# Rebalancing the sorted graph path: the gather/dense split of layer 0, rows pre-split into high and low halves, and where the one-hot stores live

A Trainium2 kernel in Tile, reviewed for correctness before it was run.

## The reference

~~~python
import numpy as np
import jax
import jax.numpy as jnp
def _softmax(x, axis=-1):
    return jax.nn.softmax(x, axis=axis)
def _gelu(x):
    return jax.nn.gelu(x, approximate=True)
def _silu(x):
    return jax.nn.silu(x)
def _sigmoid(x):
    return jax.nn.sigmoid(x)
def _layernorm(x, axis=-1, eps=1e-05):
    m = jnp.mean(x, axis=axis, keepdims=True)
    v = jnp.var(x, axis=axis, keepdims=True)
    return (x - m) / jnp.sqrt(v + eps)
def _scatter_add(tgt, idx, src, axis=0):
    return tgt.at[idx].add(src)
def _segment_sum(src, seg, n):
    return jax.ops.segment_sum(src, seg, n)
kernel_name = 'mk_gnn_resnorm_d1_gnn_r16_9d0d69'
def setup_inputs(seed: int=0):
    np.random.seed(seed)
    _w = jnp.asarray
    def _rec_inputs():
        import jax
        import jax.numpy as jnp
        _gk = jax.random.key(seed)
        x = -0.0003713 + 1 * jax.random.normal(jax.random.fold_in(_gk, 1), (6250, 256), jnp.float32)
        src = jax.random.randint(jax.random.fold_in(_gk, 2), (100000,), 0, 6250, jnp.int32)
        dst = jax.random.randint(jax.random.fold_in(_gk, 3), (100000,), 0, 6250, jnp.int32)
        _o = jnp.argsort(dst, stable=True)
        src = src[_o]
        dst = dst[_o]
        return (x, src, dst)
    x, src, dst = _rec_inputs()
    def _L0_gnn_setup():
        import jax, jax.numpy as jnp
        import numpy as np
        N_NODES = 3125
        def _gcn_layer(h_in, W, b, src, dst, norm_edge, n_nodes):
            h = h_in @ W
            msg = h[src] * norm_edge[:, None]
            agg = jax.ops.segment_sum(msg, dst, num_segments=n_nodes)
            return agg + b
        key = jax.random.key(seed)
        ks = jax.random.split(key, 8)
        n, c_in, c_out = (N_NODES, 256, 256)
        hid = 2 * c_out
        E = 50000
        x = jax.random.normal(ks[0], (n, c_in), dtype=jnp.float32)
        edge_index = jax.random.randint(ks[1], (2, E), 0, n, dtype=jnp.int64)
        def glorot(k, fan_in, fan_out):
            s = jnp.sqrt(6.0 / (fan_in + fan_out)).astype(jnp.float32)
            return jax.random.uniform(k, (fan_in, fan_out), jnp.float32, -s, s)
        return {'x': x, 'edge_index': edge_index, 'W1': glorot(ks[2], c_in, hid), 'b1': jnp.zeros((hid,), jnp.float32), 'W2': glorot(ks[3], hid, hid), 'b2': jnp.zeros((hid,), jnp.float32), 'W3': glorot(ks[4], hid, c_out), 'b3': jnp.zeros((c_out,), jnp.float32)}
    _L0_gnn_all = _L0_gnn_setup()
    _L0_gnn_in = {k: v for k, v in _L0_gnn_all.items() if k in ('W1', 'b1', 'W2', 'b2', 'W3', 'b3')}
    del _L0_gnn_all
    return {'x': x, 'src': src, 'dst': dst, 'L0_gnn_W1': _L0_gnn_in['W1'], 'L0_gnn_b1': _L0_gnn_in['b1'], 'L0_gnn_W2': _L0_gnn_in['W2'], 'L0_gnn_b2': _L0_gnn_in['b2'], 'L0_gnn_W3': _L0_gnn_in['W3'], 'L0_gnn_b3': _L0_gnn_in['b3']}
def reference(x, src, dst, L0_gnn_W1, L0_gnn_b1, L0_gnn_W2, L0_gnn_b2, L0_gnn_W3, L0_gnn_b3):
    import jax
    import jax.numpy as jnp
    def _L0_gnn_ref(x, edge_index, W1, b1, W2, b2, W3, b3):
        import jax, jax.numpy as jnp
        import numpy as np
        N_NODES = 3125
        def _gcn_layer(h_in, W, b, src, dst, norm_edge, n_nodes):
            h = h_in @ W
            msg = h[src] * norm_edge[:, None]
            agg = jax.ops.segment_sum(msg, dst, num_segments=n_nodes)
            return agg + b
        n = x.shape[0]
        loops = jnp.arange(n, dtype=edge_index.dtype)
        src = jnp.concatenate([edge_index[0], loops])
        dst = jnp.concatenate([edge_index[1], loops])
        deg = jax.ops.segment_sum(jnp.ones_like(dst, dtype=x.dtype), dst, num_segments=n)
        dinv = jnp.where(deg > 0, jax.lax.rsqrt(deg), 0.0)
        norm_edge = dinv[src] * dinv[dst]
        h = x
        for W, b in ((W1, b1), (W2, b2), (W3, b3)):
            h = jax.nn.relu(_gcn_layer(h, W, b, src, dst, norm_edge, n))
        return h
    edge_index = jnp.stack([src, dst])
    x = _layernorm(x + _L0_gnn_ref(x, edge_index, L0_gnn_W1, L0_gnn_b1, L0_gnn_W2, L0_gnn_b2, L0_gnn_W3, L0_gnn_b3), axis=-1)
    return x
_drawn_inputs = setup_inputs
def setup_inputs(seed=0):
    import zlib
    import numpy as np
    out = dict(_drawn_inputs(seed))
    spreads = {'L0_gnn_b1': (0.0, 0.267), 'L0_gnn_b2': (0.0, 0.1), 'L0_gnn_b3': (0.0, 0.1)}
    factors = {'L0_gnn_W1': 8.0}
    for name, (base, spread) in spreads.items():
        noise = np.random.default_rng([zlib.crc32(name.encode()), seed]).standard_normal(out[name].shape)
        drawn = base * np.exp(spread * noise) if base else spread * noise
        out[name] = jnp.asarray(drawn.astype(out[name].dtype))
    for name, factor in factors.items():
        out[name] = (out[name] * factor).astype(out[name].dtype)
    return out
~~~

## The kernel before

This version passed the check below.

Parts that the change does not touch are left out, as marked.

~~~python
from collections import deque
from contextlib import ExitStack
import concourse.bass as bass
import concourse.tile as tile
from concourse import mybir
from concourse.bass import ds
from concourse.masks import make_identity
from concourse._compat import with_exitstack
F32 = mybir.dt.float32
F32R = mybir.dt.float32r
BF16 = mybir.dt.bfloat16
I32 = mybir.dt.int32
U8 = mybir.dt.uint8
AF = mybir.ActivationFunctionType
ALU = mybir.AluOpType
DVE = mybir.EngineType.DVE
SP = mybir.EngineType.SP
POOL = mybir.EngineType.Pool
ACT = mybir.EngineType.Activation
P = 128
EPS = 1e-5
Q = 125
KF = 16
CAP = KF * P
GRP = 10
SOON = 2
LATE = 6
HOTS = 4
PIECE = 5
SPLIT = ((0, 0, 5), (1, 2, 8), (3, 4, 9))
SPLIT_ROWS = (10, 7, 11)
LOANED = 4
RETURN = 6
SHORT = 6
COPIED = 3
ALONE_COPIED = 3
SPARE = 1
COUNTING = 3
FEW = 24
BOTH_FROM = (28, 50, 50)
BOTH_LAG = 5
TEAM = 3
TEAMS = 4
HOME = 19
MANY = 29
ALONE = 2
G = 5
GB = Q // G
WIDE = 5
EVEN = Q // 16 * 16
def by_rows(queue, tile_rows, dram_rows, store=False):
    for s in (slice(0, EVEN), slice(EVEN, Q)):
        if store:
            queue.dma_start(out=dram_rows[s], in_=tile_rows[s])
        else:
            queue.dma_start(out=tile_rows[s], in_=dram_rows[s])
@with_exitstack
def general_path(ctx: ExitStack, tc: tile.TileContext, x, flat, wts, load_w3, room, out):
    nc = tc.nc
    w1_sb, w2_sb, w3_sb, b1, b2_sb, b3 = wts
    N, C = x.shape
    HID = w1_sb.shape[2]
    EC = flat.shape[1]
    E = flat.shape[0] * EC
    NB = (N + P - 1) // P
    NPAD = NB * P
    NBIN = NB + 1
    LAST = N - (NB - 1) * P
    NCH = (E + NB * (P - 1)) // P
    NST = NCH + 2
    KC = C // P
    KH = HID // P
    const = ctx.enter_context(tc.tile_pool(name="const", bufs=1))
    dram = ctx.enter_context(tc.tile_pool(name="dram", bufs=1, space=bass.MemoryType.DRAM))
    table0 = dram.tile([NPAD, C], F32, name="table0")
    table1 = dram.tile([NPAD, HID], F32, name="table1")
    table2 = dram.tile([NPAD, C], F32, name="table2")
    binned = dram.tile([P * NST, 1], I32, name="binned")
    b1_sb = const.tile([P, HID], F32, name="b1_sb")
    nc.scalar.dma_start(out=b1_sb, in_=bass.AP(tensor=b1.tensor, offset=b1.offset, ap=[[0, P], [1, HID]]))
    b3_sb = const.tile([P, C], F32, name="b3_sb")
    nc.scalar.dma_start(out=b3_sb, in_=bass.AP(tensor=b3.tensor, offset=b3.offset, ap=[[0, P], [1, C]]))
    agg = const.tile([P, NB, HID], F32, name="agg")
    dinv = const.tile([P, NB], F32, name="dinv")
    ident = const.tile([P, P], F32, name="ident")
    make_identity(nc, ident)
    cols_i = const.tile([P, P], I32, name="cols_i")
    nc.gpsimd.iota(cols_i, pattern=[[1, P]], base=0, channel_multiplier=0)
    cols = const.tile([P, P], F32, name="cols")
    nc.vector.tensor_copy(cols, cols_i)
    ones = const.tile([P, P], F32, name="ones")
    nc.vector.memset(ones, 1.0)
    sidx = const.tile([P, NST], I32, name="sidx")
    dlo = const.tile([P, NST], F32, name="dlo")
    blk_of = const.tile([1, NST], I32, name="blk_of")
    with tc.tile_pool(name="edges", bufs=1) as ep, \
            tc.tile_pool(name="scan", bufs=1) as sp, \
            tc.tile_pool(name="xin", bufs=4) as xp, \
            tc.tile_pool(name="ps_small", bufs=1, space=bass.MemoryType.PSUM) as pss:
        both = room[:, :2 * EC].bitcast(I32).rearrange("p (c t) -> p c t", t=2)
        nc.sync.dma_start(out=both, in_=flat)
        src_i = ep.tile([P, EC], I32, name="src_i", tag="e1")
        nc.vector.tensor_copy(src_i, both[:, :, 0])
        dst_i = ep.tile([P, EC], I32, name="dst_i", tag="e0")
        nc.vector.tensor_copy(dst_i, both[:, :, 1])
        pad = ep.tile([P, NST], I32, name="pad", tag="g0")
        nc.gpsimd.memset(pad, N * 256 + P)
        nc.sync.dma_start(out=binned.rearrange("(p g) o -> p (g o)", p=P), in_=pad)
        upper = ep.tile([P, P], F32, name="upper")
        part_i = ep.tile([P, 1], I32, name="part_i")
        nc.gpsimd.iota(part_i, pattern=[[0, 1]], base=0, channel_multiplier=1)
        part = ep.tile([P, 1], F32, name="part")
        nc.vector.tensor_copy(part, part_i)
        nc.vector.tensor_scalar(upper, cols, part, None, op0=ALU.is_gt)
        upper_eq = ep.tile([P, P], F32, name="upper_eq")
        nc.vector.tensor_scalar(upper_eq, cols, part, None, op0=ALU.is_ge)
        blk_i = ep.tile([P, EC], I32, name="blk_i", tag="e2")
# ... lines 118 to 124 left out
        cnt = ep.tile([P, NBIN], F32, name="cnt")
        for b in range(NBIN):
            eq = sp.tile([P, EC], BF16, name="eq")
            nc.vector.tensor_scalar(eq, blk, float(b), None, op0=ALU.is_equal, op1=ALU.add,
                                    accum_out=cnt[:, b:b + 1])
        tot_ps = pss.tile([P, NBIN], F32, name="tot_ps")
        nc.tensor.matmul(tot_ps, lhsT=ones, rhs=cnt, start=True, stop=True)
        tot_i = ep.tile([P, NBIN], I32, name="tot_i")
        nc.vector.tensor_scalar(tot_i, tot_ps, float(P - 1), None, op0=ALU.add)
        nch_i = ep.tile([P, NBIN], I32, name="nch_i")
        nc.vector.tensor_single_scalar(nch_i, tot_i, 7, op=ALU.logical_shift_right)
        nch = ep.tile([P, NBIN], F32, name="nch")
        nc.vector.tensor_copy(nch, nch_i)
        end = ep.tile([P, NBIN], F32, name="end")
        nc.vector.tensor_tensor_scan(end, ones[:, :NBIN], nch, 0.0, op0=ALU.mult, op1=ALU.add)
        first = ep.tile([P, NBIN], F32, name="first")
        nc.vector.tensor_sub(first, end, nch)
        before_ps = pss.tile([P, NBIN], F32, name="before_ps")
        nc.tensor.matmul(before_ps, lhsT=upper, rhs=cnt, start=True, stop=True)
        base = ep.tile([P, NBIN], F32, name="base")
        nc.vector.tensor_scalar(base, first, float(P), -1.0, op0=ALU.mult, op1=ALU.add)
        off = ep.tile([P, NBIN], F32, name="off")
# ... lines 147 to 149 left out
        for b in range(NBIN):
            mask = sp.tile([P, EC], I32, name="mask")
            nc.vector.tensor_scalar(mask, blk, float(b), None, op0=ALU.is_equal)
            rank = sp.tile([P, EC], F32, name="rank")
            nc.vector.tensor_tensor_scan(rank, ones[:, 0:1].to_broadcast([P, EC]), mask, off[:, b:b + 1], op0=ALU.mult, op1=ALU.add)
            nc.vector.copy_predicated(pos, mask, rank)
        pos_i = ep.tile([P, EC], I32, name="pos_i", tag="e0")
        nc.vector.tensor_copy(pos_i, pos)
        chunk_i = ep.tile([P, EC], I32, name="chunk_i", tag="e1")
        nc.vector.tensor_single_scalar(chunk_i, pos_i, 7, op=ALU.logical_shift_right)
        row_i = ep.tile([P, EC], I32, name="row_i", tag="e2")
# ... lines 161 to 169 left out
        totc_ps = pss.tile([NB, 1], F32, name="totc_ps")
        nc.tensor.matmul(totc_ps, lhsT=cnt[:, :NB], rhs=ones[:, 0:1], start=True, stop=True)
        totc_i = ep.tile([NB, 1], I32, name="totc_i")
        nc.vector.tensor_scalar(totc_i, totc_ps, float(P - 1), None, op0=ALU.add)
        nchc_i = ep.tile([NB, 1], I32, name="nchc_i")
        nc.vector.tensor_single_scalar(nchc_i, totc_i, 7, op=ALU.logical_shift_right)
        nchc = ep.tile([NB, 1], F32, name="nchc")
        nc.vector.tensor_copy(nchc, nchc_i)
        endc_ps = pss.tile([NB, 1], F32, name="endc_ps")
        nc.tensor.matmul(endc_ps, lhsT=upper_eq[:NB, :NB], rhs=nchc, start=True, stop=True)
        endc = ep.tile([NB, 1], F32, name="endc")
        nc.vector.tensor_copy(endc, endc_ps)
        chunk_no = ep.tile([NB, NST], I32, name="chunk_no", tag="g1")
        nc.gpsimd.iota(chunk_no, pattern=[[1, NST]], base=0, channel_multiplier=0)
        ended = ep.tile([NB, NST], F32, name="ended")
        nc.vector.tensor_scalar(ended, chunk_no, endc, None, op0=ALU.is_ge)
        for c0 in range(0, NST, 512):
            c1 = min(NST, c0 + 512)
            bo_ps = pss.tile([1, 512], F32, name="bo_ps")
            nc.tensor.matmul(bo_ps[:, :c1 - c0], lhsT=ones[:NB, 0:1], rhs=ended[:, c0:c1], start=True, stop=True)
            nc.vector.tensor_scalar(blk_of[:, c0:c1], bo_ps[:, :c1 - c0], float(NB - 1), None, op0=ALU.min)
        J = max(j for j in range(1, 25) if EC % j == 0)
        cols_b = ep.tile([P, P], BF16, name="cols_b")
        nc.vector.tensor_copy(cols_b, cols)
        lo_b = ep.tile([P, EC], BF16, name="lo_b")
        nc.vector.tensor_copy(lo_b, lo_i)
        blk_b = ep.tile([P, EC], BF16, name="blk_b")
        nc.vector.tensor_copy(blk_b, blk)
        deg_ps = pss.tile([P, NB], F32, name="deg_ps")
# ... lines 199 to 210 left out
        deg = ep.tile([P, NB], F32, name="deg")
        nc.vector.tensor_scalar(deg, deg_ps, 1.0, None, op0=ALU.add)
        root = ep.tile([P, NB], F32, name="root")
        nc.scalar.activation(root, deg, AF.Sqrt)
        nc.vector.reciprocal(dinv, root)
        real = ep.tile([P, 1], F32, name="real")
        nc.vector.tensor_scalar(real, part, float(LAST), None, op0=ALU.is_lt)
        nc.vector.tensor_mul(dinv[:, NB - 1:NB], dinv[:, NB - 1:NB], real)
        for b in range(NB):
            n = min(P, N - b * P)
            x_t = xp.tile([P, C], F32, name="x_t")
# ... lines 222 to 226 left out
        got = ep.tile([P, NST], I32, name="got", tag="g0")
        nc.sync.dma_start(out=got, in_=binned.rearrange("(p g) o -> p (g o)", p=P))
        nc.vector.tensor_single_scalar(sidx, got, 8, op=ALU.logical_shift_right)
        got_lo = ep.tile([P, NST], I32, name="got_lo", tag="g1")
# ... lines 231 to 233 left out
    onehot = ctx.enter_context(tc.tile_pool(name="onehot", bufs=6))
    work = ctx.enter_context(tc.tile_pool(name="work", bufs=2))
    small = ctx.enter_context(tc.tile_pool(name="small", bufs=4))
    ps_acc = ctx.enter_context(tc.tile_pool(name="ps_acc", bufs=4, space=bass.MemoryType.PSUM))
    ps_tr = ctx.enter_context(tc.tile_pool(name="ps_tr", bufs=2, space=bass.MemoryType.PSUM))
    ps_mm = ctx.enter_context(tc.tile_pool(name="ps_mm", bufs=2, space=bass.MemoryType.PSUM))
    AHEAD = 3
    def aggregate(table, width):
        accs = {}
        def sums(g):
# ... lines 244 to 247 left out
            hot = onehot.tile([P, P], F32, name="hot")
            nc.vector.tensor_scalar(hot, cols, dlo[:, g:g + 1], None, op0=ALU.is_equal)
            acc = ps_acc.tile([P, HID], F32, name="acc")
# ... lines 251 to 262 left out
    def transposed(b, width):
        k_n = width // P
        z = work.tile([P, HID], F32, name="z")
        nc.scalar.activation(z[:, :width], agg[:, b, :width], AF.Copy, scale=dinv[:, b:b + 1])
        zt_ps = ps_tr.tile([P, KH, P], F32, name="zt_ps")
        for k in range(k_n):
            nc.tensor.transpose(zt_ps[:, k, :], z[:, k * P:(k + 1) * P], ident)
        zt = work.tile([P, KH, P], F32, name="zt")
# ... lines 271 to 273 left out
    for b in range(NB):
        zt = transposed(b, C)
        y_ps = ps_mm.tile([P, HID], F32, name="mm")
        for k in range(KC):
            nc.tensor.matmul(y_ps, lhsT=zt[:, k, :], rhs=w1_sb[:, k, :], start=(k == 0), stop=(k == KC - 1))
        y = work.tile([P, HID], F32, name="y")
# ... lines 280 to 284 left out
    for b in range(NB):
        zt = transposed(b, HID)
        ht_ps = ps_mm.tile([P, KH, P], F32, name="mm")
# ... lines 288 to 291 left out
        ht = work.tile([P, KH, P], F32, name="ht")
        for f in range(KH):
            nc.scalar.activation(ht[:, f, :], ht_ps[:, f, :], AF.Relu, bias=b2_sb[:, f:f + 1])
        u_ps = ps_mm.tile([P, HID], F32, name="mm")
# ... lines 296 to 300 left out
    eps = const.tile([P, 1], F32, name="eps")
    nc.vector.memset(eps, EPS)
    for b in range(NB):
        n = min(P, N - b * P)
        xr = work.tile([P, C], F32, name="xr")
        nc.sync.dma_start(out=xr[:n], in_=x[b * P:b * P + n, :])
        y = work.tile([P, HID], F32, name="y")
        nc.vector.scalar_tensor_tensor(y[:n, :C], agg[:n, b, :C], dinv[:n, b:b + 1], b3_sb[:n],
                                       op0=ALU.mult, op1=ALU.add)
        r = work.tile([P, C], F32, name="r")
        nc.vector.scalar_tensor_tensor(r[:n], y[:n, :C], 0.0, xr[:n], op0=ALU.max, op1=ALU.add)
        stats = small.tile([P, nc.vector.BN_STATS_DIM], F32, name="stats")
        nc.vector.bn_stats(stats[:n], r[:n])
        mv = small.tile([P, nc.vector.BN_AGGR_DIM], F32, name="mv")
        nc.vector.bn_aggr(mv[:n], stats[:n])
        sd = small.tile([P, 1], F32, name="sd")
        nc.scalar.activation(sd[:n], mv[:n, 1:2], AF.Sqrt, bias=eps[:n])
        rs = small.tile([P, 1], F32, name="rs")
        nc.vector.reciprocal(rs[:n], sd[:n])
        o = work.tile([P, C], F32, name="o")
        nc.vector.tensor_scalar(o[:n], r[:n], mv[:n, 0:1], rs[:n], op0=ALU.subtract, op1=ALU.mult)
        nc.scalar.dma_start(out=out[b * P:b * P + n, :], in_=o[:n])
def rows_of(room, g):
    at = g // 10 * 2560 % room.shape[1]
    return room[:Q, at:at + 2560].rearrange("p (b c) -> p b c", b=10)
@with_exitstack
def sorted_path(ctx: ExitStack, tc: tile.TileContext, x, edges, starts, found, wts, biases, room, late, out):
# ... lines 328 to 332 left out
    N, C = x.shape
    HID = w1_sb.shape[2]
    EC = d.shape[1]
    NB = N // Q
    KC = C // P
    KH = HID // P
    NG = NB // GRP
    CUTS = NB // PIECE
    const = ctx.enter_context(tc.tile_pool(name="sconst", bufs=1))
    dram = ctx.enter_context(tc.tile_pool(name="sdram", bufs=1, space=bass.MemoryType.DRAM))
    tables = [dram.tile([N + 1, w], F32, name=f"tab{i}") for i, w in enumerate((C, HID, C))]
    both_halves = [dram.tile([N + 1, 2 * C], F32, name=f"both{n}") for n in range(2)]
    kept = dram.tile([MANY, Q, NB * Q], U8, name="kept")
    all_parts = const.tile([P, NB, 2 * C], F32R, name="parts")
    parts = all_parts[:Q]
    src = const.tile([P, NB, KF], I32, name="ssrc")
    dlo = const.tile([P, NB, KF + 1], F32, name="sdlo")
    rest = const.tile([P, NG, 2], I32, name="rest")
    dinv = const.tile([Q, NB], F32, name="sdinv")
    NW = -(-MANY * GB // Q)
    slots = const.tile([P, NW, 2, Q], BF16, name="slots")
    ps_mat = ctx.enter_context(tc.tile_pool(name="sps_mat", bufs=1, space=bass.MemoryType.PSUM))
    mat_bank = ps_mat.tile([P, HID], F32, name="mat_ps")
    win_bank = ps_mat.tile([P, HID], F32, name="win_ps")
    ident_r = const.tile([P, P], F32R, name="ident_r")
    ident = ident_r.bitcast(F32)
    cols = const.tile([P, P], F32, name="scols")
    loops = const.tile([P, P], U8, name="loops")
    own0 = const.tile([Q, 1], F32, name="own0")
    scratch = w2_sb.rearrange("p k n -> p (k n)")
    held, idle = {}, {}
    def free(name, bank=None):
        held[name] -= 1
        if name in idle:
            idle[name].append(bank)
    def take(name, most):
        while held.get(name, 0) >= most:
            yield 1
        held[name] = held.get(name, 0) + 1
    common = deque([win_bank])
    early_copy = [None]
    def one_of_common(left):
# ... lines 375 to 442 left out
    with tc.tile_pool(name="sdeg1", bufs=1) as dp1, tc.tile_pool(name="sdeg", bufs=2) as dp, \
            tc.tile_pool(name="ps_deg", bufs=2, space=bass.MemoryType.PSUM) as psd:
        ed = dp1.tile([P, NB, KF, 2], I32, name="ed")
        last_x = dp1.tile([P, GRP * C], F32, name="last_x")[:Q].rearrange("p (b c) -> p b c", b=GRP)
# ... lines 447 to 454 left out
        VS = Q + 1
        same = dp1.tile([P, P], F32, name="same")
        keys_i = dp1.tile([P, G * NB], I32, name="keys_i")
        base_i = dp1.tile([P, NB], I32, name="base_i")
        low_i = dp1.tile([P, 2], I32, name="slow_i")
        low = dp1.tile([P, 2], F32, name="slow")
        ones_b = dp1.tile([P, 1], BF16, name="ones_b")
        step = dp1.tile([P, Q], F32, name="step")
        eps = const.tile([P, 1], F32, name="seps")
        zero = dp1.tile([1, HID], F32, name="szero")
        keys = const.tile([P, G * NB], BF16, name="keys")
        own_i = dp1.tile([Q, 1], I32, name="sown_i")
        member = dp1.tile([P, NB], BF16, name="member")
        hot_rest = dp1.tile([P, NG, Q], BF16, name="hot_rest")
# ... lines 469 to 478 left out
        def beyond():
            behind = dp1.tile([P, NB], F32, name="behind")
            nc.vector.tensor_sub(behind, ends, more)
            here = dp1.tile([P, NB], F32, name="here")
# ... lines 483 to 486 left out
            place = dp1.tile([P, NG], F32, name="place")
            nc.vector.reduce_sum(place, behind.rearrange("p (g b) -> p g b", b=GRP), axis=mybir.AxisListType.X)
            place_i = dp1.tile([P, NG], I32, name="place_i")
# ... lines 490 to 494 left out
        def rest_counted():
# ... lines 496 to 500 left out
            node = dp1.tile([P, NB], F32, name="node")
            nc.vector.tensor_mul(node, of, member)
            nodes = dp1.tile([P, NG], F32, name="nodes")
# ... lines 504 to 506 left out
        def counted(g):
# ... lines 508 to 510 left out
            near = dp.tile([P, 2, GRP, KF], BF16, name="near")
# ... lines 512 to 514 left out
            full = dp.tile([P, GRP, VS], BF16, name="sfull")
            nc.vector.tensor_tensor(full, every, dlo[:, gs, KF - 1:KF].to_broadcast([P, GRP, VS]), op=ALU.is_gt)
            begun = dp.tile([P, GRP, VS], BF16, name="begun")
            nc.vector.tensor_tensor(begun, every, dlo[:, gs, 0:1].to_broadcast([P, GRP, VS]), op=ALU.is_gt)
            part_ps = psd.tile([VS, GRP, KF], F32, name="part_ps")
            full_ps = psd.tile([VS, GRP], F32, name="full_ps")
# ... lines 521 to 527 left out
            below = dp.tile([VS, GRP, KF], F32, name="sbelow")
            nc.vector.tensor_scalar(below, part_ps, low[:VS, 1:2], None, op0=ALU.is_lt)
            n_part = dp.tile([VS, GRP], F32, name="n_part")
            nc.vector.reduce_sum(n_part, below, axis=mybir.AxisListType.X)
            n_below = dp.tile([VS, GRP], F32, name="n_below")
            nc.vector.scalar_tensor_tensor(n_below, full_ps, float(KF), n_part, op0=ALU.mult, op1=ALU.add)
            deg_ps = psd.tile([Q, GRP], F32, name="sdeg_ps")
            nc.tensor.matmul(deg_ps, lhsT=step[:VS, :], rhs=n_below, start=True, stop=False)
            nc.tensor.matmul(deg_ps, lhsT=hot_rest[:, g // GRP, :], rhs=member[:, gs], start=False, stop=True)
            root = dp.tile([Q, GRP], F32, name="sroot")
# ... lines 538 to 541 left out
            for b in range(GRP):
                if g >= 2 * GRP and b % 2:
                    nc.vector.tensor_scalar(v[:, b, :], v[:, b, :], dinv[:, g + b:g + b + 1], None, op0=ALU.mult)
                else:
                    nc.scalar.activation(v[:, b, :], v[:, b, :], AF.Copy, scale=dinv[:, g + b:g + b + 1])
                if b % 5 == 4:
                    by_rows(nc.sync, v[:, b - 4:b + 1, :],
                            tables[0][(g + b - 4) * Q:(g + b + 1) * Q, :].rearrange("(b p) c -> p b c", p=Q), store=True)
            yield
        def in_parts(g):
# ... lines 552 to 554 left out
        with tc.manual_schedule():
            soon, later = range(0, 3 * GRP, GRP), range(3 * GRP, NB, GRP)
            load_edges(SP, nc.sync, [g + b for g in soon for b in range(4)])
            load_x(nc.sync, rows_of(room, 3 * GRP), 3 * GRP)
            load_edges(SP, nc.sync, [g + b for g in later for b in range(4)])
            load_edges(ACT, nc.scalar, [g + b for g in soon for b in range(4, 8)])
# ... lines 561 to 566 left out
            for table in (*tables, *both_halves):
                nc.sync.dma_start(out=table[N:N + 1, :], in_=zero[:, :table.shape[1]])
            nc.vector.tensor_copy(cols, keys_i[:, :P])
            nc.vector.tensor_copy(ident_r, same)
# ... lines 571 to 574 left out
            def search():
                nonlocal idle_slots
                if idle_slots > 0:
                    idle_slots -= 1
                else:
                    idle_slots = next(searches) // 2
            stages = [counted(g) for g in range(0, NB, GRP)]
            for k in range(NG + 2):
# ... lines 583 to 589 left out
            while seen == 0:
                next(searches)
            for g in range(2 * GRP, NB, GRP):
                in_parts(g)
            late_w()
            nc.vector.tensor_copy(keys, keys_i)
    MW = -(-NB * Q // 4 // 8) * 8
    places = made, *used = [room[:Q, n * MW:(n + 1) * MW].bitcast(U8)[:, :NB * Q].rearrange("p (k v) -> p k v", v=Q)
                            for n in range(3)]
    HW = -(-WIDE * (Q + G * NB) // 2 // 4) * 4
    hot_rooms = [room[:, 3 * MW + n * HW:][:, :HW].bitcast(BF16)[:, :WIDE * (Q + G * NB)] for n in range(2)]
    first_rows = [room[:, at:at + C] for at in range(3 * MW + 2 * HW, room.shape[1] - 4 * C - C + 1, C)]
    b1_sb = room[:, room.shape[1] - 4 * C:][:, :HID]
    turned = [room[:, room.shape[1] - n * C:][:, :KC * Q].rearrange("p (k v) -> p k v", v=Q) for n in (2, 1)]
    pair = KH * 2 * Q
    zt2, ht2 = [room[:, room.shape[1] - n * pair:][:, :pair].rearrange("p (k v) -> p k v", v=2 * Q) for n in (2, 1)]
    wide_rows = [room[:, at:at + HID] for at in range(MW, room.shape[1] - 2 * pair - HID + 1, HID)]
    team_sums = [wide_rows.pop()[:Q] for _ in range(TEAM)]
    last_rows = [room[:, at:at + C] for at in range(3 * MW, room.shape[1] - C + 1, C)]
    x_rows = [last_rows.pop()[:Q] for _ in range(2)]
    turn = 0
    onehot = ctx.enter_context(tc.tile_pool(name="sonehot", bufs=3))
    work = ctx.enter_context(tc.tile_pool(name="swork", bufs=2))
    small = ctx.enter_context(tc.tile_pool(name="ssmall", bufs=4))
    early = ctx.enter_context(ExitStack())
    one = early.enter_context(ExitStack())
    pairs = one.enter_context(tc.tile_pool(name="spairs", bufs=1))
    hot_stores = deque([pairs.tile([P, WIDE * (Q + G * NB)], BF16, name="hot_pair"), *hot_rooms])
    pieces = one.enter_context(tc.tile_pool(name="spieces", bufs=5))
    def split_rows_of(stack, name, i, width):
        pool = stack.enter_context(tc.tile_pool(name=name, bufs=1))
        return deque(pool.tile([P, 2 * width], F32R, name=f"halves{n}") for n in range(SPLIT_ROWS[i]))
    split = split_rows_of(one, "sfirst_split", 0, C)
    nc.sync.dma_start(out=b1_sb, in_=bass.AP(tensor=b1.tensor, offset=b1.offset, ap=[[0, P], [1, HID]]))
    ps_cols = ctx.enter_context(tc.tile_pool(name="sps_cols", bufs=1, space=bass.MemoryType.PSUM))
    near = ps_cols.tile([P, 512], F32, name="near_cols")
    near_cols = near[:, :G * NB]
    nc.vector.tensor_copy(near_cols, keys)
    ps_sum = ctx.enter_context(tc.tile_pool(name="sps_sum", bufs=1, space=bass.MemoryType.PSUM))
    accs = [ps_sum.tile([P, HID], F32, name=f"sacc{n}") for n in range(3)]
    mm_bank = ps_sum.tile([P, HID], F32, name="smm")
    tr_bank = ps_sum.tile([P, HID], F32, name="str")
    common += accs + [mm_bank, tr_bank, mat_bank]
    def counts(blocks, places, rush=0, at_once=False):
        def bank_for_pair():
            if at_once:
                return common.popleft() if len(common) > SPARE and len(full) < COUNTING else None
            if held.get("tr", 0) == 0:
                held["tr"] = 1
                return tr_bank
        def bank_back(bank):
            if at_once:
                common.append(bank)
            else:
                cooling.append(ticks + SOON)
        def compared(out, numbers):
            shape = list(out.shape)
# ... lines 647 to 733 left out
    RING = 3
# ... lines 735 to 858 left out
    def layer(i, width, gathered, dense, after, rows, first=0, spacing=1.0, extras=(), filler=None):
# ... lines 860 to 879 left out
        def go_fixed(chunk):
            for item in list(fixed):
                if item[0] <= chunk:
                    wait = next(item[1], None)
                    if wait is None:
                        fixed.remove(item)
                    else:
                        item[0] = chunk + wait
        def go(chunk):
            for item in list(going):
                if item[0] <= chunk + late:
                    wait = next(item[1], None)
                    if wait is None:
                        going.remove(item)
                    else:
                        item[0] = chunk + late + min(wait, item[2])
        def need(chunk, name, most):
            nonlocal late
# ... lines 898 to 901 left out
        def sum_bank(name, most):
            nonlocal late
            if i == 0:
                while not common:
# ... lines 906 to 908 left out
                    go(chunk)
                return common.popleft()
            need(now, name, most)
            return idle[name].pop(0)
        def ended(chunk, b, acc, bank="acc"):
            most = LATE if chunk < total - 2 * KF else 1
            going.append([chunk + late + min((3, SOON, LATE)[i], most), after(b, acc, bank), most])
            for item in going:
                item[2] = most
        team_ended[0] = lambda b, acc, bank: ended(now, b, acc, bank)
        hots = []
        def more_hots():
            c0 = len(hots) * HOTS
            n = min(HOTS, len(gathered) * (KF + 1) - c0)
            if n > 0:
                at = gathered[0] * (KF + 1) + c0
                hot = onehot.tile([P, HOTS, Q], F32R, name="shot")
                nc.vector.tensor_tensor(hot[:, :n], near_cols[:, :Q].unsqueeze(1).to_broadcast([P, n, Q]),
                                        dlo.rearrange("p b j -> p (b j)")[:, at:at + n].unsqueeze(2).to_broadcast([P, n, Q]),
                                        op=ALU.is_equal)
                hots.append(hot)
        def converted(m, c):
            piece = pieces.tile([Q, PIECE, Q], F32R, name="piece")
            convert = nc.vector.tensor_copy if i == 2 and c % 4 == 1 else nc.scalar.copy
            made_or_read = places[m % len(places)] if i == 0 else used[m % 2] if m else made
            convert(piece, made_or_read[:, c * PIECE:(c + 1) * PIECE, :])
            return piece
        got = [None] * (done // PIECE)
        landed, split_rows = {}, {}
        hi_lag, lo_lag, lag = SPLIT[i]
        def of_both(c):
            return items[c][1] is not None and items[c][1] >= BOTH_FROM[i]
        def halved(c):
            return 0 <= c < total and items[c][1] is not None and not of_both(c) and i > 0
        acc = None
        shared, rows = rows[:2], rows[2:]
        def gather(c):
            nonlocal turn
            n, b, j = items[c]
            table = both_halves[i // 2] if of_both(c) else tables[i]
            if b is None:
                row, at = shared[n % 2], rest[:, n, 0:1]
            elif of_both(c):
                row, at = split.popleft(), src[:, b, j:j + 1]
                split_rows[c] = row
            else:
                row, at = rows[turn % len(rows)], src[:, b, j:j + 1]
                (landed if i > 0 else split_rows)[c] = row
                turn += 1
            nc.gpsimd.indirect_dma_start(out=row, out_offset=None, in_=table,
                                         in_offset=bass.IndirectOffsetOnAxis(ap=at, axis=0))
        def product(c):
            nonlocal acc
            n, b, j = items[c]
            if b is None:
                return
            if j == 0:
                acc = sum_bank("acc", 2 if i == 1 else 3)
                if i != 1:
                    nc.tensor.matmul(acc[:Q], lhsT=ident_r[:Q, :Q], rhs=parts[:, b], start=True, stop=False)
            if i == 1 and j == KF - LATE:
                by_rows(nc.sync, own_row, tables[1][b * Q:(b + 1) * Q, :])
            several = [(j, split_rows.pop(c))]
            if j == KF - 1:
                several.append((KF, shared[b // GRP % 2]))
            for k, row in several:
                at = n * (KF + 1) + k
                if at % HOTS == 0:
                    more_hots()
                hot = hots[at // HOTS][:, at % HOTS]
                if row.dtype != F32R:
                    hot = hot.bitcast(F32)
                size = min(row.shape[1], HID)
                for c0 in range(0, row.shape[1], size):
                    nc.tensor.matmul(acc[:Q, :size], lhsT=hot, rhs=row[:, c0:c0 + size], start=(i == 1 and k == c0 == 0),
                                     stop=(k == KF and c0 + size == row.shape[1]))
            halves = several[0][1]
            if i == 1 and halves in loaned:
                on_loan.remove(halves)
            if halves.dtype == F32R and (returning is None or halves not in loaned):
                split.append(halves)
            if j == KF - 1:
                if i == 1:
                    nc.scalar.activation(own_row, own_row, AF.Copy, scale=dinv[:, b:b + 1])
                ended(now, b, acc)
        ahead = 4 if i == 2 else 2
        bank = "acc_d" if i == 2 else "acc"
        with tc.manual_schedule():
            more_hots()
            to_sum = 0
            for chunk in range(total + (BOTH_LAG, SHORT, lag)[i]):
                now = chunk
                if i == 1:
                    lag = SPLIT[i][2] if returning is None else max(SHORT, SPLIT[i][2] - (chunk - returning) // 2)
                elif chunk >= lag > BOTH_LAG and (items[min(chunk, total) - lag][1] or 0) >= BOTH_FROM[i]:
                    lag -= 1
                if chunk < total:
                    gather(chunk)
                if halved(chunk - hi_lag):
                    halves = split_rows[chunk - hi_lag] = split.popleft()
                    if i == 1 and halves in loaned:
                        on_loan.append(halves)
                    nc.scalar.copy(halves[:, :width], landed[chunk - hi_lag])
                if halved(chunk - lo_lag):
                    halves = split_rows[chunk - lo_lag]
                    nc.vector.tensor_sub(halves[:, width:], landed.pop(chunk - lo_lag), halves[:, :width].bitcast(F32))
                while to_sum <= chunk - lag:
                    product(to_sum)
                    to_sum += 1
                go(chunk)
                go_fixed(chunk)
                until = min(len(dense) * NB, begun + int((chunk + 1 - first) * NB / spacing))
                if i == 0:
                    until = min(until, done + 4)
                if chunk >= total - 1:
                    until = len(dense) * NB
                while done < until:
                    m, k = divmod(done, NB)
                    if k == 0:
                        if chunk < total - 1 and (len(there) <= m or there[m] > chunk):
                            break
                        assert len(there) > m
# ... lines 1031 to 1033 left out
                    if k % PIECE == 0:
                        while len(got) < min(len(dense) * CUTS, done // PIECE + 1 + ahead):
                            n, c = divmod(len(got), CUTS)
                            if n > m and (len(there) <= n or there[n] > chunk):
                                break
                            got.append(converted(n, c))
                    nc.tensor.matmul(acc_d[:Q], lhsT=got[done // PIECE][:, k % PIECE, :], rhs=parts[:, k],
                                     start=(k == 0), stop=(k == NB - 1))
                    done += 1
                    if k == NB - 1:
                        finished += 1
                        ended(chunk, dense[m], acc_d, bank)
            assert not fixed
            while going:
                late += 1
                go(chunk)
                if filler is not None:
                    next(filler, None)
            while filler is not None and begun % PIECE:
# ... lines 1053 to 1059 left out
    def after1(b, acc, bank):
        got = []
        yield from take("zs", 2)
        zs = work.tile([Q, HID], F32, name="szs")
# ... lines 1064 to 1084 left out
        y = work.tile([Q, HID], F32, name="st")
# ... lines 1086 to 1090 left out
    def after2(b, acc, bank):
        got = []
        soon = SOON + 2
        if bank == "acc":
            yield from take("zs", 2)
            zs = work.tile([Q, HID], F32, name="szs")
# ... lines 1097 to 1166 left out
        u = work.tile([Q, HID], F32, name="st").rearrange("p (h c) -> p h c", h=2)
# ... lines 1168 to 1175 left out
        for to, h in runs:
# ... lines 1177 to 1179 left out
            else:
                nc.scalar.copy(parts[:, to, :C], u[:, h])
        here = [(to, h) for to, h in runs if to.start not in waiting]
        yield SOON
        for to, h in here:
            nc.vector.tensor_sub(parts[:, to, C:], u[:, h], parts[:, to, :C].bitcast(F32))
    def after3(b, acc, bank):
# ... lines 1187 to 1190 left out
        y = work.tile([Q, HID], F32, name="szs")[:, :C]
# ... lines 1192 to 1195 left out
        r_o = work.tile([Q, HID], F32, name="st")
# ... lines 1197 to 1199 left out
        stats = small.tile([Q, nc.vector.BN_STATS_DIM], F32, name="sstats")
        nc.vector.bn_stats(stats, r)
        mv = small.tile([Q, nc.vector.BN_AGGR_DIM], F32, name="smv")
        nc.vector.bn_aggr(mv, stats)
        sd = small.tile([Q, 1], F32, name="ssd")
        nc.scalar.activation(sd, mv[:, 1:2], AF.Sqrt, bias=eps[:Q])
        yield SOON
        rs = small.tile([Q, 1], F32, name="srs")
        nc.vector.reciprocal(rs, sd)
        nc.vector.tensor_scalar(o, r, mv[:, 0:1], rs, op0=ALU.subtract, op1=ALU.mult)
        free("y")
        by_rows(nc.scalar, o, out[b * Q:(b + 1) * Q, :], store=True)
    now = 0
    few, many, every = list(range(FEW)), list(range(MANY)), list(range(NB))
    def both_stored(n, first):
        for b in (*range(first, NB, GRP // 2), *range(0, first, GRP // 2)):
            to = slice(b, b + GRP // 2)
            by_rows(nc.sync, parts[:, to].bitcast(F32),
                    both_halves[n][b * Q:(b + GRP // 2) * Q, :].rearrange("(b p) c -> p b c", p=Q), store=True)
            yield 5
    def steps(b):
        return (NB - b) * KF + NG - b // GRP
    def other_parts():
        for g in (0, GRP):
            for h in range(0, GRP, PIECE):
# ... lines 1225 to 1229 left out
                yield 1
    first = 16
    spacing = 14.0
    layer(0, C, every[FEW:], few, after1, first_rows, first, spacing, [(0, other_parts()), (2, both_stored(0, 2 * GRP)), (0, searches), (1, counts(few, places, GB, True))])
    assert len(common) == 7
    def last_weights():
        load_w2()
        load_w3()
        yield 1
    one.close()
    two = early.enter_context(ExitStack())
    pairs = two.enter_context(tc.tile_pool(name="slate_pairs", bufs=1))
    hot_stores = deque(pairs.tile([P, WIDE * (Q + G * NB)], BF16, name=f"hot_pair{n}") for n in range(2))
    split = split_rows_of(two, "swide_split", 1, HID)
    split += loaned
    own_row = two.enter_context(tc.tile_pool(name="sown_row", bufs=1)).tile([P, HID], F32, name="own_row")[:Q]
    groups = [every[g * TEAM:(g + 1) * TEAM] for g in range(TEAMS)]
    gap = (steps(TEAM * TEAMS) - 60) // (MANY - FEW)
    layer(1, HID, every[TEAM * TEAMS:], [], after2, wide_rows,
          extras=[(5, last_weights()), (1, teams(groups)), (20, home())]
          + [(10 + gap * n, counts([b], (made,))) for n, b in enumerate(many[FEW:])]
          + [(steps(TEAM * TEAMS) - 2 * KF, fetch_first())], filler=ahead_of_time())
    assert begun % PIECE == 0
    there[:] = [0]
    fetch(many[1], 6)
    early.close()
    b3_sb = ctx.enter_context(tc.tile_pool(name="slate_bias", bufs=1)).tile([P, C], F32, name="sb3")
    nc.sync.dma_start(out=b3_sb, in_=bass.AP(tensor=b3.tensor, offset=b3.offset, ap=[[0, P], [1, C]]))
    pieces = ctx.enter_context(tc.tile_pool(name="slate_pieces", bufs=6))
    split = split_rows_of(ctx, "ssplit", 2, C)
    spacing = (steps(MANY) - 14) / (MANY - begun / NB)
    layer(2, C, every[MANY:], many, after3, last_rows, 4, spacing)
@with_exitstack
def kernel_body(ctx: ExitStack, tc: tile.TileContext, x, edges, dst, w1, b1, w2, b2, w3, b3, out):
    nc = tc.nc
    N, C = x.shape
    HID = w1.shape[1]
    NB = N // Q
    NT = NB + 1
    EC = (edges.shape[0] - CAP) // P
    KC = C // P
    KH = HID // P
    flat = edges[:P * EC, :].rearrange("(p c) t -> p c t", p=P)
    wpool = ctx.enter_context(tc.tile_pool(name="weights", bufs=1))
    w13 = wpool.tile([P, KC * HID], F32, name="w13")
    w1_sb = w13.rearrange("p (k n) -> p k n", n=HID)
    w3_sb = w13.rearrange("p (k n) -> p k n", n=C)
    w2_sb = wpool.tile([P, KH, HID], F32, name="w2_sb")
    b2_sb = wpool.tile([P, KH], F32, name="b2_sb")
    room = wpool.tile([P, 40 * C], F32, name="room")
    d = wpool.tile([P, EC], F32, name="d")
    nxt = wpool.tile([P, 1], F32, name="nxt")
    ones = wpool.tile([P, 1], F32, name="fones")
    starts = wpool.tile([1, NT], I32, name="starts")
    other = wpool.tile([1, 1], I32, name="other")
    line = wpool.tile([P, NT], F32, name="line")
    more = wpool.tile([P, NB], F32, name="more")
    ends = wpool.tile([P, NB], F32, name="ends")
    with tc.tile_pool(name="find", bufs=1) as fp, \
            tc.tile_pool(name="ps_find", bufs=1, space=bass.MemoryType.PSUM) as psf:
        d_i = fp.tile([P, EC], I32, name="d_i")
        next_i = fp.tile([P, 1], I32, name="next_i")
        far_i = fp.tile([P, EC], I32, name="far_i")
# ... lines 1293 to 1302 left out
        thr_i = fp.tile([P, NT], I32, name="thr_i")
        thr = fp.tile([P, NT], F32, name="thr")
        own_i = fp.tile([NT, 1], I32, name="own_i")
        own = fp.tile([NT, 1], F32, name="own_thr")
        ident = fp.tile([P, P], F32, name="fident")
        within = fp.tile([P, NB], F32, name="within")
        warm = fp.tile([1, 1], F32, name="warm")
        with tc.manual_schedule():
# ... lines 1311 to 1328 left out
            full = fp.tile([P, NT], F32, name="full")
            nc.vector.tensor_scalar(full, thr, nxt, None, op0=ALU.is_gt)
            sel = fp.tile([P, NT], F32, name="sel")
            nc.vector.scalar_tensor_tensor(sel, thr, d[:, 0:1], full, op0=ALU.is_gt, op1=ALU.subtract)
            half = (EC + 1) // 2
            row_ps = [psf.tile([NT, half], F32, name=f"row_ps{h}") for h in range(2)]
            tot_ps = psf.tile([NT, 2], F32, name="ftot_ps")
# ... lines 1336 to 1340 left out
            falls = fp.tile([P, 2, EC], F32, name="falls")
# ... lines 1342 to 1344 left out
            parts = fp.tile([NT, 2], F32, name="parts")
            for h in range(2):
                c0, c1 = h * half, min(EC, (h + 1) * half)
                below = fp.tile([NT, half], F32, name=f"below{h}")
                nc.vector.tensor_scalar(below[:, :c1 - c0], row_ps[h][:, :c1 - c0], own, None, op0=ALU.is_lt, op1=ALU.add,
                                        accum_out=parts[:, h:h + 1])
            tot = fp.tile([NT, 2], F32, name="ftot")
            nc.vector.tensor_copy(tot, tot_ps)
            in_row = fp.tile([NT, 1], F32, name="in_row")
            nc.vector.scalar_tensor_tensor(in_row, parts[:, 0:1], parts[:, 1:2], tot[:, 1:2], op0=ALU.add, op1=ALU.mult)
            at = fp.tile([NT, P], F32, name="at")
            nc.vector.scalar_tensor_tensor(at, tot[:, 0:1].to_broadcast([NT, P]), float(EC),
                                           in_row.to_broadcast([NT, P]), op0=ALU.mult, op1=ALU.add)
            line_ps = psf.tile([P, NT], F32, name="line_ps")
            nc.tensor.matmul(line_ps, lhsT=at, rhs=ident[:NT, :NT], start=True, stop=True)
            bad = fp.tile([P, 1], F32, name="bad")
            nc.vector.reduce_sum(bad, falls, axis=mybir.AxisListType.XY)
            bad_ps = psf.tile([1, 1], F32, name="bad_ps")
# ... lines 1363 to 1365 left out
            length = fp.tile([P, NB], F32, name="length")
# ... lines 1367 to 1369 left out
            over = fp.tile([1, NB], F32, name="over")
            n_over = fp.tile([1, 1], F32, name="n_over")
# ... lines 1372 to 1382 left out
_INS = ["x", "edges", "dst", "L0_gnn_W1", "L0_gnn_b1", "L0_gnn_W2", "L0_gnn_b2", "L0_gnn_W3", "L0_gnn_b3"]
def kernel(**inputs):
# ... lines 1385 to 1401 left out
    for name in _INS:
        a = arrays[name]
        feeds[f"in_{name}"] = a
        args.append(nc.dram_tensor(f"in_{name}", a.shape, mybir.dt.from_np(a.dtype), kind="ExternalInput").ap())
    args.append(nc.dram_tensor("out_0", inputs["x"].shape, F32, kind="ExternalOutput").ap())
# ... lines 1407 to 1411 left out
~~~

## The change

The change moves the layer-0 boundary so that 22 blocks go through count matrices and the rest through gathers. From block 26 on, the gathers, including the overflow rows of groups 3 and 4, read a table that already holds high and low halves. The second such table is dropped, since only layer 0 uses one. The dedicated one-hot tile is removed, and its SBUF pays for an eleventh split row. In its place a third one-hot store is opened inside `room` once layer 0's plain gather rows are no longer needed.

~~~diff
--- before.py
+++ after.py
@@ -26,20 +26,21 @@
 SOON = 2
 LATE = 6
 HOTS = 4
 PIECE = 5
-SPLIT = ((0, 0, 5), (1, 2, 8), (3, 4, 9))
-SPLIT_ROWS = (10, 7, 11)
+SPLIT_ROWS = (11, 7, 11)
 LOANED = 4
 RETURN = 6
 SHORT = 6
 COPIED = 3
 ALONE_COPIED = 3
 SPARE = 1
 COUNTING = 3
-FEW = 24
-BOTH_FROM = (28, 50, 50)
+FEW = 22
+BOTH_FROM = 26
 BOTH_LAG = 5
+SPLIT = ((0, 0, BOTH_LAG), (1, 2, 8), (3, 4, 9))
+EXTRA = 0
 TEAM = 3
 TEAMS = 4
 HOME = 19
 MANY = 29
@@ -340,9 +341,9 @@
     CUTS = NB // PIECE
     const = ctx.enter_context(tc.tile_pool(name="sconst", bufs=1))
     dram = ctx.enter_context(tc.tile_pool(name="sdram", bufs=1, space=bass.MemoryType.DRAM))
     tables = [dram.tile([N + 1, w], F32, name=f"tab{i}") for i, w in enumerate((C, HID, C))]
-    both_halves = [dram.tile([N + 1, 2 * C], F32, name=f"both{n}") for n in range(2)]
+    both_halves = dram.tile([N + 1, 2 * C], F32, name="both")
     kept = dram.tile([MANY, Q, NB * Q], U8, name="kept")
     all_parts = const.tile([P, NB, 2 * C], F32R, name="parts")
     parts = all_parts[:Q]
     src = const.tile([P, NB, KF], I32, name="ssrc")
@@ -563,9 +564,9 @@
             numbers()
             load_edges(POOL, nc.gpsimd, range(8, GRP))
             beyond()
             load_edges(POOL, nc.gpsimd, [g + b for g in range(GRP, NB, GRP) for b in range(8, GRP)])
-            for table in (*tables, *both_halves):
+            for table in (*tables, both_halves):
                 nc.sync.dma_start(out=table[N:N + 1, :], in_=zero[:, :table.shape[1]])
             nc.vector.tensor_copy(cols, keys_i[:, :P])
             nc.vector.tensor_copy(ident_r, same)
             nc.vector.tensor_copy(loops, same)
@@ -597,8 +598,9 @@
     places = made, *used = [room[:Q, n * MW:(n + 1) * MW].bitcast(U8)[:, :NB * Q].rearrange("p (k v) -> p k v", v=Q)
                             for n in range(3)]
     HW = -(-WIDE * (Q + G * NB) // 2 // 4) * 4
     hot_rooms = [room[:, 3 * MW + n * HW:][:, :HW].bitcast(BF16)[:, :WIDE * (Q + G * NB)] for n in range(2)]
+    late_hot_room = room[:, 3 * MW + 2 * HW + 2 * C:][:, :HW].bitcast(BF16)[:, :WIDE * (Q + G * NB)]
     first_rows = [room[:, at:at + C] for at in range(3 * MW + 2 * HW, room.shape[1] - 4 * C - C + 1, C)]
     b1_sb = room[:, room.shape[1] - 4 * C:][:, :HID]
     turned = [room[:, room.shape[1] - n * C:][:, :KC * Q].rearrange("p (k v) -> p k v", v=Q) for n in (2, 1)]
     pair = KH * 2 * Q
@@ -612,10 +614,9 @@
     work = ctx.enter_context(tc.tile_pool(name="swork", bufs=2))
     small = ctx.enter_context(tc.tile_pool(name="ssmall", bufs=4))
     early = ctx.enter_context(ExitStack())
     one = early.enter_context(ExitStack())
-    pairs = one.enter_context(tc.tile_pool(name="spairs", bufs=1))
-    hot_stores = deque([pairs.tile([P, WIDE * (Q + G * NB)], BF16, name="hot_pair"), *hot_rooms])
+    hot_stores = deque(hot_rooms)
     pieces = one.enter_context(tc.tile_pool(name="spieces", bufs=5))
     def split_rows_of(stack, name, i, width):
         pool = stack.enter_context(tc.tile_pool(name=name, bufs=1))
         return deque(pool.tile([P, 2 * width], F32R, name=f"halves{n}") for n in range(SPLIT_ROWS[i]))
@@ -936,19 +937,24 @@
         got = [None] * (done // PIECE)
         landed, split_rows = {}, {}
         hi_lag, lo_lag, lag = SPLIT[i]
         def of_both(c):
-            return items[c][1] is not None and items[c][1] >= BOTH_FROM[i]
+            n, b, _ = items[c]
+            return i == 0 and (n * GRP if b is None else b) >= BOTH_FROM
         def halved(c):
-            return 0 <= c < total and items[c][1] is not None and not of_both(c) and i > 0
+            return 0 <= c < total and items[c][1] is not None and i > 0
         acc = None
+        of_ten = {}
         shared, rows = rows[:2], rows[2:]
         def gather(c):
             nonlocal turn
             n, b, j = items[c]
-            table = both_halves[i // 2] if of_both(c) else tables[i]
+            table = both_halves if of_both(c) else tables[i]
+            if (b, j) == (BOTH_FROM, BOTH_LAG + 1):
+                hot_stores.appendleft(late_hot_room)
             if b is None:
-                row, at = shared[n % 2], rest[:, n, 0:1]
+                row, at = split.popleft() if of_both(c) else shared[n % 2], rest[:, n, 0:1]
+                of_ten[n] = row
             elif of_both(c):
                 row, at = split.popleft(), src[:, b, j:j + 1]
                 split_rows[c] = row
             else:
@@ -969,9 +975,9 @@
             if i == 1 and j == KF - LATE:
                 by_rows(nc.sync, own_row, tables[1][b * Q:(b + 1) * Q, :])
             several = [(j, split_rows.pop(c))]
             if j == KF - 1:
-                several.append((KF, shared[b // GRP % 2]))
+                several.append((KF, of_ten[b // GRP]))
             for k, row in several:
                 at = n * (KF + 1) + k
                 if at % HOTS == 0:
                     more_hots()
@@ -995,14 +1001,12 @@
         bank = "acc_d" if i == 2 else "acc"
         with tc.manual_schedule():
             more_hots()
             to_sum = 0
-            for chunk in range(total + (BOTH_LAG, SHORT, lag)[i]):
+            for chunk in range(total + (SHORT if i == 1 else lag)):
                 now = chunk
                 if i == 1:
                     lag = SPLIT[i][2] if returning is None else max(SHORT, SPLIT[i][2] - (chunk - returning) // 2)
-                elif chunk >= lag > BOTH_LAG and (items[min(chunk, total) - lag][1] or 0) >= BOTH_FROM[i]:
-                    lag -= 1
                 if chunk < total:
                     gather(chunk)
                 if halved(chunk - hi_lag):
                     halves = split_rows[chunk - hi_lag] = split.popleft()
@@ -1018,9 +1022,9 @@
                 go(chunk)
                 go_fixed(chunk)
                 until = min(len(dense) * NB, begun + int((chunk + 1 - first) * NB / spacing))
                 if i == 0:
-                    until = min(until, done + 4)
+                    until = min(until, done + 3)
                 if chunk >= total - 1:
                     until = len(dense) * NB
                 while done < until:
                     m, k = divmod(done, NB)
@@ -1210,13 +1214,13 @@
         free("y")
         by_rows(nc.scalar, o, out[b * Q:(b + 1) * Q, :], store=True)
     now = 0
     few, many, every = list(range(FEW)), list(range(MANY)), list(range(NB))
-    def both_stored(n, first):
+    def both_stored(first):
         for b in (*range(first, NB, GRP // 2), *range(0, first, GRP // 2)):
             to = slice(b, b + GRP // 2)
             by_rows(nc.sync, parts[:, to].bitcast(F32),
-                    both_halves[n][b * Q:(b + GRP // 2) * Q, :].rearrange("(b p) c -> p b c", p=Q), store=True)
+                    both_halves[b * Q:(b + GRP // 2) * Q, :].rearrange("(b p) c -> p b c", p=Q), store=True)
             yield 5
     def steps(b):
         return (NB - b) * KF + NG - b // GRP
     def other_parts():
@@ -1228,10 +1232,10 @@
                 yield 1
                 nc.vector.tensor_sub(parts[:, gs, C:], held_x, parts[:, gs, :C].bitcast(F32))
                 yield 1
     first = 16
-    spacing = 14.0
-    layer(0, C, every[FEW:], few, after1, first_rows, first, spacing, [(0, other_parts()), (2, both_stored(0, 2 * GRP)), (0, searches), (1, counts(few, places, GB, True))])
+    spacing = 15.0
+    layer(0, C, every[FEW:], few, after1, first_rows, first, spacing, [(0, other_parts()), (2, both_stored(2 * GRP)), (0, searches), (1, counts(many[:FEW + EXTRA], places, GB, True))])
     assert len(common) == 7
     def last_weights():
         load_w2()
         load_w3()
@@ -1243,12 +1247,12 @@
     split = split_rows_of(two, "swide_split", 1, HID)
     split += loaned
     own_row = two.enter_context(tc.tile_pool(name="sown_row", bufs=1)).tile([P, HID], F32, name="own_row")[:Q]
     groups = [every[g * TEAM:(g + 1) * TEAM] for g in range(TEAMS)]
-    gap = (steps(TEAM * TEAMS) - 60) // (MANY - FEW)
+    gap = (steps(TEAM * TEAMS) - 60) // (MANY - FEW - EXTRA)
     layer(1, HID, every[TEAM * TEAMS:], [], after2, wide_rows,
           extras=[(5, last_weights()), (1, teams(groups)), (20, home())]
-          + [(10 + gap * n, counts([b], (made,))) for n, b in enumerate(many[FEW:])]
+          + [(10 + gap * n, counts([b], (made,))) for n, b in enumerate(many[FEW + EXTRA:])]
           + [(steps(TEAM * TEAMS) - 2 * KF, fetch_first())], filler=ahead_of_time())
     assert begun % PIECE == 0
     there[:] = [0]
     fetch(many[1], 6)
~~~

## The check

The check is the build for the chip, then a run in the instruction-level simulator with its race detector on. The run must end, and the outputs must be finite and agree with the reference within bounds. The ways it can end:

A. it passes
B. a data race: two accesses to the same memory (SBUF, PSUM or DRAM) that nothing orders, a PSUM bank conflict among them
C. a semaphore race: a wait that different increments can meet, or an increment or clear that is not ordered with a wait and can change what the wait sees
D. deadlock or hang: instructions wait on each other for ever, whether the build finds the cycle, the simulator stops, or the run times out
E. NaN or inf turns up in an output or on the way
F. wrong values: finite, but they differ from the reference by more than the check allows
G. a read of memory that was never written or still holds another tile's data, or an access out of bounds
H. the build refuses the kernel: no space, an operand or instruction that the hardware rules do not allow, or a check of the builder such as low-precision accumulation
I. the chip stops the program with an error

## The review, before the run

**Column map of `room` (10240 columns).** `MW` = 1568 and `HW` = 940. The count places fill 0..4704 and `hot_rooms` fill 4704..6584. `first_rows` gives ten rows from 6584, and the first two are `shared` (6584..7096). `late_hot_room` is 7096..8036, over the plain rows 2 to 5.

**Layer 0, late store: safe.** Blocks 22–25 use the plain rows. With lag 5, the product of (25,15) is written at the chunk that gathers (26,4). The store is opened at (26,6). Later gathers pop from `split`. Group 2's overflow row sits in `shared[0]`, outside the store.

**Split rows: safe.** Six are out at lag 5. The overflow rows of groups 3 and 4 are never returned, because only `several[0][1]` is appended. That makes at most 8 of 11. `of_ten` keeps them for the products of their groups.

**Order of the halves table: safe.** `both_stored` starts at chunk 2 with ten stores spaced 5, so the last comes near chunk 47. The first gather from the table is near chunk 65. The zero row N is still written.

**PSUM: safe.** The identity matmul with `start=True` covers all 512 columns. Later 256- and 512-column products therefore accumulate onto bits already set, as the Trainium skill's PSUM page describes. The F32 overflow row still gets `hot.bitcast(F32)`.

**Space: safe.** Stage one loses a 3750-byte tile and gains a 2048-byte row. One DRAM table goes.

**Loop ends: safe.** Layer 0 runs `total + 5` chunks and layer 2 `total + 9`, so every product is issued.

**Least trusted: the new test in `gather`.** `if (b, j) == (BOTH_FROM, BOTH_LAG + 1): hot_stores.appendleft(late_hot_room)` has no `i == 0`, although `of_both` does.
- Layer 1 gathers `every[12:]`, so it also reaches (26, 6), at about chunk 14·16 + 2 + 6 = 232.
- `hot_stores` is by then the new two-tile deque, so the late room becomes its first entry.
- Layer 1 still runs `counts([b], (made,))` for seven blocks, with `gap` = (612 − 60)//7 = 78. Starts at 244, 322, 400 and 478 fall after the append.

In layer 1, 7096..8036 has another owner. `wide_rows` starts at 1568 with stride 512 and has 13 entries. `team_sums` pops 7712, 7200 and 6688. The late room covers one team row entirely and parts of the other two.

The four teams of three blocks are 600 block products against 612 chunks, so they probably run through most of the layer. One-hot fills would then land on live team sums, or team sums on a filled one-hot store. All of these are views of the one `room` tile. The automatic dependencies order the accesses but do not restore the overwritten data, so no race is reported. Bf16 zeros and ones read as fp32 are finite and give wrong sums. The opposite overlap could make bf16 NaNs from low mantissa halves. If the hidden `teams` code were done with its sums before chunk 244, the overlap would be harmless.

**Second doubt.** The first store in layer 0 is now `hot_rooms[0]` (4704..5644) instead of a private tile. `rows_of(room, 10)` spans 2560..5120. If the hidden lines of `other_parts` read `held_x` there, the first fill comes earlier than before and may precede the last of those reads.

**Smaller doubts.** The gap between layer-1 counts falls from 110 to 78 chunks with one `made` place, so successive counts could overlap. Two stores rather than three until chunk 71 may slow the early counts. There are fewer blocks and more chunks than before, so this is probably fine.

Chances: A 25%, B 3%, C 1%, D 2%, E 9%, F 50%, G 2%, H 7%, I 1%.
Forecast: F

## The result

The version produced NaN or inf.

~~~text
NonfiniteError: room_61 has 57 nan elements, 0.178125%
~~~

## The repair

A later version passed the same check. Against the failing version:

~~~diff
--- before.py
+++ after.py
@@ -943,19 +943,19 @@
         def halved(c):
             return 0 <= c < total and items[c][1] is not None and i > 0
         acc = None
         of_ten = {}
         shared, rows = rows[:2], rows[2:]
         def gather(c):
             nonlocal turn
             n, b, j = items[c]
             table = both_halves if of_both(c) else tables[i]
-            if (b, j) == (BOTH_FROM, BOTH_LAG + 1):
+            if (i, b, j) == (0, BOTH_FROM, BOTH_LAG + 1):
                 hot_stores.appendleft(late_hot_room)
             if b is None:
                 row, at = split.popleft() if of_both(c) else shared[n % 2], rest[:, n, 0:1]
                 of_ten[n] = row
             elif of_both(c):
                 row, at = split.popleft(), src[:, b, j:j + 1]
                 split_rows[c] = row
             else:
                 row, at = rows[turn % len(rows)], src[:, b, j:j + 1]
~~~

## Why

**Fault.** The change adds these lines to `gather`:

`if (b, j) == (BOTH_FROM, BOTH_LAG + 1):`
`    hot_stores.appendleft(late_hot_room)`

`gather` lives in `layer`, which runs for all three layers, and the test does not name a layer. Layer 0 gathers `every[FEW:]`, blocks 22 to 49, and meets (26, 6) as meant. Layer 1 gathers `every[TEAM * TEAMS:]`, blocks 12 to 49, and meets (26, 6) again, at about chunk 14·16 + 2 + 6 = 232. Layer 2 starts at block 29 and never does.

By layer 1, `hot_stores` is a new deque of two private tiles. The second append puts the room view at its front.

**Who owns those columns in layer 1.** `late_hot_room` is columns 7096..8036 of `room`. `wide_rows` starts at 1568 and steps by 512. `team_sums` pops its last three rows:

- 7712..8224
- 7200..7712
- 6688..7200

Together they cover the whole late store on partitions 0 to 124. Layer 1 still runs `counts([b], (made,))` with starts at 10 + 78n. The starts at 244, 322, 400 and 478 come after the append.

**How NaN comes about.** The tool counts 57 elements as 0.178125 %, so the checked access has 32,000 elements. A store holds `WIDE * (Q + G * NB)` = 5·(125 + 250) bf16 columns, and 128·250 = 32,000. That fits a count matmul reading the 250-column part of one one-hot pair.

If fp32 sums were written over it after the fill, half of the bf16 elements are low mantissa halves. With evenly spread bits, such a half has exponent 255 and a nonzero mantissa with chance 1/256 · 127/128. Over 16,000 low halves that is 62 NaNs, or about 61 on 125 of 128 partitions. The tool counted 57. High halves of finite fp32 numbers cannot be NaN.

The reverse overlap does not explain the message. Bf16 zeros and ones read as fp32 give 0, 1, a subnormal or a number just above 1, all finite. It can still spoil sums, but only as wrong values, which a check of the final output would show later.

The accesses are views of one tile, so their dependencies are tracked, and no race was reported. Ordering does not stop one owner from overwriting the other's live data.

**Repair.** One line changes, to `if (i, b, j) == (0, BOTH_FROM, BOTH_LAG + 1):`. Layer 0 still opens the store once its plain gather rows have been consumed. Layer 1 keeps its two private tiles, so no one-hot store lies in the `team_sums` columns. That removes the sharing; it is a cure and does not merely silence the check.

The rest of the change stays in the passing version: the new `FEW` and `BOTH_FROM`, the single `both_halves`, `of_ten`, the split rows, the `hot_rooms` as first stores, `spacing` and `gap`.

**Not settled.** The message gives neither instruction nor dtype. Most of `counts`, with the compare that fills the store, and all of `teams` are left out. Other views have 32,000 elements too, such as `zt2[:, k]` (128·250) and a `[Q, C]` row (125·256). The reading as a one-hot operand rests on the size, the NaN rate and the one-line repair. Which team row, count and chunk met is not shown.

## On a chip

Yes, by the code: both users address the same `room` columns, so team sums would overwrite one-hot data or the reverse, and the count matrices or aggregates would be wrong or NaN. Nothing shown suggests that the chip would raise an error. This rests on the code's column arithmetic and on the simulator's NaN as the sign that the two uses overlap in time; it was not run on a chip.

## The review in hindsight

The review named the cause: the missing `i == 0`, the second meeting of (26, 6) in layer 1, and the overlap of 7096..8036 with the three team rows. The column map decided it. It chose another letter, giving F 50 % and E 9 %.

The step that went wrong is "Bf16 zeros and ones read as fp32 are finite and give wrong sums. The opposite overlap could make bf16 NaNs from low mantissa halves." Both halves are true, but the second was left as a possibility and not counted. With evenly spread low bits, about one bf16 element in 512 of overwritten fp32 data is NaN, so a single 250-column operand overwritten on 125 partitions would hold about 60. One such read is all but certain to contain some.

The check lists NaN "on the way" as its own outcome, so a nonfinite value in the middle ends the run before wrong sums can reach the final comparison. The review had also estimated that the team work runs through most of the layer, which makes writes between a fill and its matmuls likely. With that, E should have stood above F.

None of its doubts about `hot_rooms[0]` against `held_x`, the shorter `gap` and the slower early counts stopped the passing version.

## What to carry to other kernels

When a one-time event is keyed on loop indices inside a function that several phases call, list every phase whose indices reach that key, and check who owns the released memory in each of them. Dependency tracking on one large scratch tile orders its views but does not keep two owners' live data apart, so work out the column ranges by hand. When fp32 data can land under a bf16 view, expect about one NaN in 512 elements where the low bits are evenly spread, so a NaN check may fire before any comparison of results. The element count and percentage in such a message can then point to the operand.
